# A change to a kernel

A Trainium2 kernel in raw Bass. Each change is traced through the code before it is run; then its result is given, and at the end why.

## The inputs

From the reference program:

~~~python
kernel_name = 'mk_hybrid_d1_jaxref_r8_30f164'
~~~

The reference program's inputs, by name, type and shape:

~~~text
L0_attn_a_x: float32 [8, 256, 128]
L0_attn_a_Qw: float32 [128, 128]
L0_attn_a_Kw: float32 [128, 128]
L0_attn_a_Vw: float32 [128, 128]
L0_attn_b_W_DQ: float32 [64, 8]
L0_attn_b_W_UQ: float32 [8, 64]
L0_attn_b_W_DKV: float32 [128, 8]
L0_attn_b_W_UKV: float32 [16, 128]
L0_attn_b_W_QR: float32 [64, 8]
L0_attn_b_W_KR: float32 [64, 8]
L0_attn_b_W_O: float32 [8, 8]
L0_attn_b_q_norm_w: float32 [8]
L0_attn_b_k_norm_w: float32 [8]
L0_ffn_ln1_g: float32 [128]
L0_ffn_ln1_b: float32 [128]
L0_ffn_ln2_g: float32 [128]
L0_ffn_ln2_b: float32 [128]
L0_ffn_wq: float32 [128, 128]
L0_ffn_bq: float32 [128]
L0_ffn_wk: float32 [128, 128]
L0_ffn_bk: float32 [128]
L0_ffn_wv: float32 [128, 128]
L0_ffn_bv: float32 [128]
L0_ffn_wo: float32 [128, 128]
L0_ffn_bo: float32 [128]
L0_ffn_gate_w: float32 [128, 8]
L0_ffn_gate_b: float32 [8]
L0_ffn_w1: float32 [8, 128, 512]
L0_ffn_b1: float32 [8, 512]
L0_ffn_w2: float32 [8, 512, 128]
L0_ffn_b2: float32 [8, 128]
~~~

## The kernel

This version passes the check below. Parts that the changes do not touch are left out, as marked.

~~~python
from contextlib import ExitStack
import concourse.bass as bass
from concourse import mybir
F32 = mybir.dt.float32
BF16 = mybir.dt.bfloat16
I32 = mybir.dt.int32
ALU = mybir.AluOpType
ACT = mybir.ActivationFunctionType
AX_X = mybir.AxisListType.X
P = 128
B, S = 8, 256
T = B * S
NT = T // P
CH = 512
NC = T // CH
H, DH = 16, 8
E, F = 8, 512
FC = F // P
NR = NT + E - 1
SHIFT = P - 2
NX = 8
WARM = 16
DENSE = 12
SLOTS = 3
SLOT = H * S
LN_EPS = 1e-5
RMS_EPS = 1.1920929e-07
NEG = -1e30
ONES16 = 0x3F803F80
HEAD_SCALE = DH ** -0.5
PB = P * S
QPARTS = 5
GC = 8 * DH + 8
def at_least(eng, sem, count):
    if isinstance(count, int) and count <= 0:
        return
    eng.wait_ge(sem, count)
def hybrid_block_kernel(nc, a, out):
    ctx = ExitStack()
    with ctx:
        ctx.enter_context(nc.allow_non_contiguous_dma("small weights are laid out on load"))
        def sb(name, shape, dt=F32):
            return ctx.enter_context(nc.sbuf_tensor(name, shape, dt))
        def sems(prefix, names):
            each = {n: ctx.enter_context(nc.semaphore(prefix + "_" + n)) for n in names.split()}
            return each
        q_parts = nc.dram_tensor("q_parts", (B, QPARTS, P * S), BF16, kind="Internal")
        k_parts = nc.dram_tensor("k_parts", (B, 3, P * S), BF16, kind="Internal")
        hat_rows = [nc.dram_tensor(f"hat_rows{i}", (T, P), F32, kind="Internal") for i in range(2)]
        moe_out = nc.dram_tensor("moe_out", (T + NR * P, P), F32, kind="Internal")
        X = sb("X", [P, T])
        HAT = sb("HAT", [P, T])
        U = sb("U", [P, T])
        V = sb("V", [P, T])
        XT = sb("XT", [P, T])
        QP = sb("QP", [P, 3 * T], BF16)
        KP = sb("KP", [P, 3 * T], BF16)
        QS = sb("QS", [P, SLOTS * SLOT], BF16)
        KS = sb("KS", [P, SLOTS * SLOT], BF16)
        VP = sb("VP", [P, 2 * H * 32])
        PR = sb("PR", [P, 8 * CH])
        OT = sb("OT", [P, S])
        OTOK = sb("OTOK", [P, S])
        RC = sb("RC", [P, S])
        RES, RES2 = (sb(n, [P, 2 * CH]) for n in ("RES", "RES2"))
        MN = sb("MN", [P, 2 * 2 * 8])
        MHI = sb("MHI", [8, 2 * S], BF16)
        MLO = sb("MLO", [8, 2 * S], BF16)
        W1 = sb("W1", [P, E * F])
        W2 = sb("W2", [P, E * F])
        B1C = sb("B1C", [P, E * FC])
        B2R = sb("B2R", [P, E * P])
        wa = {n: sb("a_" + n, [P, P]) for n in ("Qw", "Kw", "Vw")}
        WN = RES[:, 0:2 * P]
        WQ, WK, WV, WO = (sb(n, [P, P]) for n in ("WQ", "WK", "WV", "WO"))
        GW = sb("GW", [P, E])
        GBR = sb("GBR", [P, E])
        BVR = sb("BVR", [P, P])
        BOR = sb("BOR", [P, P])
        COLS = sb("COLS", [P, 8])
        BQ, BK, G1, BE1, G2, BE2, QNW, KNW = (COLS[:, i:i + 1] for i in range(8))
        EPS = sb("EPS", [P, 2])
        TABLE = sb("TABLE", [P, 1])
        BDQK = sb("BDQK", [P, 2 * P])
        BDQ, BDK = BDQK[:, 0:P], BDQK[:, P:2 * P]
        BDG, BDV, BDO = (sb(n, [P, P]) for n in ("BDG", "BDV", "BDO"))
        SMALL = sb("SMALL", [P, 64])
        IDF = sb("IDF", [P, P])
        IDB = sb("IDB", [P, P], BF16)
        MSK = sb("MSK", [P, 2 * P], BF16)
        MSKT = sb("MSKT", [P, P], BF16)
        TRI = sb("TRI", [P, P], BF16)
        ONB = sb("ONB", [P, P], BF16)
        SELT = sb("SELT", [P, GC])
        BLK = sb("BLK", [P, P])
        BLKP = sb("BLKP", [P, P])
        BLKO = sb("BLKO", [P, P])
        REV = sb("REV", [P, E])
        J128 = sb("J128", [P, NT])
        I24 = sb("I24", [P, NR])
        IOTA = sb("IOTA", [P, P])
        COL = sb("COL", [P, 1])
        DUMP = sb("DUMP", [P, NR])
        ST = sb("ST", [P, NT * 6])
        tok = {n: sb("t_" + n, [P, NT]) for n in ("a", "b", "mean", "var", "std", "rstd", "c", "rt", "nm", "rs")}
        R = {n: RES[:, i * P:(i + 1) * P] for i, n in enumerate(("lg", "eq", "hot", "cnt", "s0", "s1", "slot"))}
        HOTB = sb("HOTB", [P, NT * E], BF16)
        RT_ = {n: sb("r_" + n, [P, E]) for n in ("n", "m0", "m1", "base")}
        TOP = sb("TOP", [P, NT])
        SLF = sb("SLF", [P, NT])
        SLOTI = sb("SLOTI", [P, NT], I32)
        CMP = RC[:, 0:NR * E]
        EXF = sb("EXF", [P, NR])
        EXI = sb("EXI", [P, NR], I32)
        IDS = sb("IDS", [P, NR], I32)
        HII = sb("HII", [P, NT], I32)
        HIF, LOF = (sb(n, [P, NT]) for n in ("HIF", "LOF"))
        GIDS = sb("GIDS", [P, NR], I32)
        GF, EF = (sb(n, [P, NR]) for n in ("GF", "EF"))
        SUMS = sb("SUMS", [P, 3 * NR])
        bank = [ctx.enter_context(nc.psum_tensor(f"bank{i}", [P, CH], F32)) for i in range(8)]
        QT = PR[:, 4 * S:4 * S + T]
        KT = U
        PA = PR[:, 0:2 * S]
        PT = PR[:, 2 * S:4 * S]
        SQ, TOK = ([PR[:, o + i * CH:o + (i + 1) * CH] for i in range(n)] for o, n in ((0, 2), (2 * CH, 3)))
        MS, SD, INV = ([PR[:, 7 * CH + o + i * 64:7 * CH + o + (i + 1) * 64] for i in range(2)] for o in (0, P, 2 * P))
        KW, KK = PR[:, 5 * CH:6 * CH], PR[:, 6 * CH:7 * CH]
        TWS = V
# ... lines 130 to 135 left out
        GATH = XT
        RAW = [RES[:, g * S:(g + 1) * S] for g in range(2)]
        ld = sems("ld", "x wa wb ffn blk small moe b1")
        cst = sems("cst", "pool dve ones")
        ph = sems("phase", "pe act dve pool sp")
        step = sems("step", "dve act")
        norm_names = "var std hat xt_ps xt "
        parts_names = " qa ka r2 q_done parts0 parts1 parts2 parts3"
        pa = sems("a", norm_names + "q_ps k_ps v_ps q_ev k_ev v_ev b1_ps scored maxed exped pt_ps pt o_ps done")
        core_names = ("qk_in0 qk_in1 qk_ready scored maxed m_t m_hi m_lo shift0 shift1 st exped pv v_padded raw0 raw1 selected "
                      "inverted normed turned o_t projected added")
        ffn_names = ("v_var v_std v_hat v_xt_ps v_xt logits hot prefix slots experts "
                     "split tile1 slot1 sums gids ids x_t x_tb w1 up mid relu down y xu back0 back1 back2 back3 done")
        s_pre = sems("p", norm_names + "var2 std2 q_ps k_ps v_ps v_ev u0 qk_ps sq ms sd scaled turned g_ps kw kk" + parts_names)
        s_core = sems("c", core_names)
        s_post = sems("e", ffn_names)
        routed = [sems(f"rows{i}", "stored out0 out1 out2 out3 " + " ".join(f"in{j}" for j in range(NX))) for i in range(2)]
# ... lines 153 to 155 left out
        FFN, ATTN_B = "ffn", "attention b"
        LAYERS = (FFN, ATTN_B, FFN)
        EARLY = 12
        s_out = ctx.enter_context(nc.semaphore("s_out"))
        counts = {"dve": 0, "act": 0}
        def dve_then(dve, ins):
            counts["dve"] += 1
            ins.then_inc(step["dve"], 1)
            dve.wait_ge(step["dve"], counts["dve"])
        def phase_end(eng, own, k):
            eng.drain().then_inc(own, 1)
            for other in (ph["pe"], ph["act"], ph["dve"], ph["pool"], ph["sp"]):
                if other is not own:
                    eng.wait_ge(other, k)
        def clear(eng, phase):
            for sem in phase.values():
                eng.sem_clear(sem)
        def tile_(buf, t, n=1):
            return buf[:, t * P:(t + n) * P]
        def hat_(t):
            return tile_(HAT, t)
        def stats(dve, src, t):
            return dve.bn_stats(ST[:, 6 * t:6 * t + 6], tile_(src, t))
        def part(buf, c, i):
            return buf[:, 6 * c * S:6 * (c + 1) * S].rearrange("p (b i s) -> p b i s", i=3, s=S)[:, :, i, :]
        def halves(x):
            return x.rearrange("p (b s) -> p b s", s=S)
        def ln_variance(dve, s, src, first, lo, hi):
            for t in range(first, hi):
                last = stats(dve, src, t)
            if first < hi:
                dve_then(dve, last)
            st = ST[:, 6 * lo:6 * hi].rearrange("p (t k) -> p t k", k=6)
            me, ve, mo, vo = (st[:, :, i] for i in (1, 2, 4, 5))
            ta, tb, mean, var = (tok[n][:, lo:hi] for n in ("a", "b", "mean", "var"))
            dve.tensor_tensor(ta, me, mo, ALU.subtract)
            dve.tensor_tensor(tb, ve, vo, ALU.add)
            dve_then(dve, dve.tensor_tensor(mean, me, mo, ALU.add))
# ... lines 194 to 198 left out
        def ln_scale(dve, s, twice, lo, hi, k):
            ta, tb, var, rstd = (tok[n][:, lo:hi] for n in ("a", "b", "var", "rstd"))
            dve.wait_ge(s["std"], k)
            dve_then(dve, dve.reciprocal(rstd, tok["std"][:, lo:hi]))
            if twice:
                dve_then(dve, dve.tensor_tensor(ta, var, rstd, ALU.mult))
                dve.tensor_tensor(ta, ta, rstd, ALU.mult).then_inc(s["var2"], 1)
                dve.wait_ge(s["std2"], 1)
                dve_then(dve, dve.reciprocal(tb, tok["c"][:, lo:hi]))
                dve_then(dve, dve.tensor_tensor(tok["rt"][:, lo:hi], tb, rstd, ALU.mult))
        def ln_hat(dve, s, src, twice, lo, hi):
            mean, scale = tok["mean"], tok["rt" if twice else "rstd"]
            for t in range(lo, hi):
                dve.tensor_scalar(hat_(t), tile_(src, t), mean[:, t:t + 1], scale[:, t:t + 1],
                                  ALU.subtract, ALU.mult).then_inc(s["hat"], 1)
        def ln_dve(dve, s, src, twice, first=0):
            ln_variance(dve, s, src, first, 0, NT)
            ln_scale(dve, s, twice, 0, NT, 1)
            ln_hat(dve, s, src, twice, 0, NT)
        def deviation(act, s, lo, hi, k):
            act.wait_ge(s["var"], k)
            act.activation(tok["std"][:, lo:hi], tok["var"][:, lo:hi], ACT.Sqrt, bias=EPS[:, 0:1]).then_inc(s["std"], 1)
        def ln_act(act, s, twice):
            act.activation(TABLE[:, :], EPS[:, 0:1], ACT.Sqrt)
            deviation(act, s, 0, NT, 1)
            if twice:
                act.wait_ge(s["var2"], 1)
                act.activation(tok["c"][:, :], tok["a"][:, :], ACT.Sqrt, bias=EPS[:, 0:1]).then_inc(s["std2"], 1)
        def warm(pe, n, bk=7):
            for _ in range(n):
                pe.matmul(bank[bk][:, 0:S], IDB[:, :], MSK[:, :], start=True, stop=True)
        def dense(pe, n, bk):
            for _ in range(n):
                pe.matmul(bank[bk][:, :], IDB[:, :], QP[:, 0:CH], start=True, stop=True)
        def transpose_chunk(pe, s, c):
            pe.wait_ge(s["hat"], 4 * c + 4)
            for i in range(4):
                last = pe.transpose(bank[c][:, i * P:(i + 1) * P], hat_(4 * c + i), IDF[:, :])
            last.then_inc(s["xt_ps"], 1)
        def transpose_pe(pe, s):
            warm(pe, WARM)
            for c in range(NC):
                transpose_chunk(pe, s, c)
        def transpose_act(act, s, gain=None, bias=None, chunks=range(NC)):
            for c in chunks:
                act.wait_ge(s["xt_ps"], c + 1)
                dst = XT[:, c * CH:(c + 1) * CH]
                if gain is None:
                    act.activation(dst, bank[c][:, :], ACT.Copy).then_inc(s["xt"], 1)
                else:
                    act.activation(dst, bank[c][:, :], ACT.Identity, scale=gain, bias=bias).then_inc(s["xt"], 1)
        def attn_a_pe(pe):
# ... lines 251 to 269 left out
            pe.wait_ge(ld["b1"], 16)
            pe.transpose(bank[6][:, 0:E * FC], B1R, IDF[0:E * FC, 0:E * FC]).then_inc(s["b1_ps"], 1)
            for step_ in range(NT + 2):
                t = step_
                if t < NT:
# ... lines 275 to 277 left out
                    pe.matmul(bank[t % 2][:, w - P:w], IDB[:, :], MSK[:, 0:P], start=False, stop=True)\
                        .then_inc(s["scored"], 1)
                t = step_ - 1
                if 0 <= t < NT:
                    pe.wait_ge(s["exped"], t + 1)
                    at_least(pe, s["pt"], t - 1)
                    for k in range(t % 2 + 1):
# ... lines 285 to 296 left out
        def attn_a_act(act):
# ... lines 298 to 301 left out
            for c in range(NC):
                act.wait_ge(s["q_ps"], c + 1)
                act.activation(QT[:, c * CH:(c + 1) * CH], bank[4 + c % 2][:, :], ACT.Copy).then_inc(s["q_ev"], 1)
                act.wait_ge(s["v_ps"], c + 1)
                act.activation(V[:, c * CH:(c + 1) * CH], bank[c][:, :], ACT.Copy).then_inc(s["v_ev"], 1)
            act.activation(TABLE[:, :], EPS[:, 0:1], ACT.Exp)
            act.wait_ge(s["b1_ps"], 1)
            act.activation(B1C[:, :], bank[6][:, 0:E * FC], ACT.Copy)
            for t in range(NT + 1):
                w = (t % 2 + 1) * P
                if t < NT:
                    act.wait_ge(s["maxed"], t + 1)
                    at_least(act, s["pt_ps"], t - 1)
                    act.activation(PA[:, (t % 2) * S:(t % 2) * S + w], bank[t % 2][:, 0:w], ACT.Exp,
                                   bias=tok["nm"][:, t:t + 1], scale=float(P) ** -0.5,
                                   accum_out=tok["rs"][:, t:t + 1]).then_inc(s["exped"], 1)
                t, w = t - 1, ((t - 1) % 2 + 1) * P
                if t >= 0:
                    act.wait_ge(s["pt_ps"], t + 1)
                    at_least(act, s["o_ps"], t - 1)
                    act.activation(PT[:, (t % 2) * S:(t % 2) * S + w], bank[2 + t % 2][:, 0:w], ACT.Copy)\
                        .then_inc(s["pt"], 1)
        def attn_a_dve(dve):
# ... lines 325 to 330 left out
            for step_ in range(NT + 2):
                t = step_
                if t < NT:
                    w = (t % 2 + 1) * P
                    dve.wait_ge(s["scored"], t + 1)
                    dve_then(dve, dve.tensor_reduce(out=tok["a"][:, t:t + 1], in_=bank[t % 2][:, 0:w], axis=AX_X,
                                                    op=ALU.max))
                    dve.tensor_scalar(tok["nm"][:, t:t + 1], tok["a"][:, t:t + 1], -(float(P) ** -0.5), None,
                                      ALU.mult).then_inc(s["maxed"], 1)
                t = step_ - 2
                if 0 <= t < NT:
# ... lines 342 to 345 left out
                    if t:
                        dve.wait_ge(s["done"], t)
                        stats(dve, X, t - 1)
        def slot_of(b):
            return (b % SLOTS) * SLOT
        def core_pe(pe, s, causal, wout):
            def scores(b, n):
                if n == 0 and isinstance(b, int):
                    pe.wait_ge((s["qk_in0"], s["qk_in1"])[b], 96)
                elif n == 0:
                    pe.wait_ge(s["qk_ready"], b + 1)
                at_least(pe, s["maxed"], 16 * b + n - 1)
                dst = bank[n % 2]
                for qt in range(2):
                    w = P if causal and qt == 0 else S
                    d = dst[:, qt * S:qt * S + w]
                    last = pe.matmul(d, QS[0:SHIFT, bass.ds(slot_of(b) + n * S + qt * P, P)],
                                     KS[0:SHIFT, bass.ds(slot_of(b) + n * S, w)], start=True, stop=not causal)
                    if causal:
                        last = pe.matmul(d[:, w - P:w], IDB[:, :], MSK[:, 0:P], start=False, stop=True)
                last.then_inc(s["scored"], 1)
            def shifted(b, n):
                if n == 0:
                    pe.wait_ge(s["shift0"], 32 * (b + 1))
                if n == 8:
                    pe.wait_ge(s["shift1"], 32 * (b + 1))
                at_least(pe, s["exped"], 16 * b + n - 1)
                dst = bank[2 + n % 2]
                for kt in range(2):
                    lo = P if causal and kt else 0
                    d = dst[:, kt * S:kt * S + S - lo]
                    last = pe.matmul(d, KS[:, bass.ds(slot_of(b) + n * S + kt * P, P)],
                                     QS[:, bass.ds(slot_of(b) + n * S + lo, S - lo)],
                                     start=True, stop=not causal)
                    if causal:
                        last = pe.matmul(d[:, 0:P], IDB[:, :], MSKT[:, :], start=False, stop=True)
                last.then_inc(s["st"], 1)
            def maxima(b, u):
                pe.wait_ge(s["maxed"], 16 * b + 8 * u + 8)
                at_least(pe, s["m_lo"], 2 * b + u)
                for qt in range(2):
                    last = pe.transpose(bank[5][0:8, u * S + qt * P:u * S + (qt + 1) * P],
                                        MN[:, u * 16 + qt * 8:u * 16 + qt * 8 + 8], IDF[:, :])
                last.then_inc(s["m_t"], 1)
            def values(b, q, kt):
                if kt == 0:
                    pe.wait_ge(s["exped"], 16 * b + 4 * q + 4)
                    pe.wait_ge(s["v_padded"], 4 * b + q + 1)
                if kt == 0 and q == 0:
                    at_least(pe, s["raw0"], b)
                if kt == 0 and q == 2:
                    at_least(pe, s["raw1"], b)
                lo = P if causal and kt else 0
                for j in range(4):
                    h, n = 4 * j + q, 4 * q + j
                    last = pe.matmul(bank[4 if q < 2 else 7][32 * j:32 * j + 32, lo:S],
                                     VP[:, (kt * H + h) * 32:(kt * H + h + 1) * 32],
                                     PR[:, (n % 8) * CH + kt * S:(n % 8) * CH + kt * S + S - lo],
                                     start=(q % 2 == 0 and kt == 0), stop=(q % 2 == 1 and kt == 1))
                if kt == 1:
                    last.then_inc(s["pv"], 1)
            def select(b, k):
                g, qt = k // 2, k % 2
                if k == 0:
                    pe.wait_ge(s["raw0"], b + 1)
                    at_least(pe, s["added"], b)
                if k == 2:
                    pe.wait_ge(s["raw1"], b + 1)
                o = (2 * qt + g) * GC
                last = pe.matmul(bank[6][:, o:o + GC], RAW[g][:, qt * P:(qt + 1) * P], SELT[:, :], start=True, stop=True)
                if k == 3:
                    last.then_inc(s["selected"], 1)
            def turn(b):
                pe.wait_ge(s["normed"], b + 1)
                for qt in range(2):
                    last = pe.transpose(bank[6][:, qt * P:(qt + 1) * P], OTOK[:, qt * P:(qt + 1) * P], IDF[:, :])
                last.then_inc(s["turned"], 1)
            def project(b):
                pe.wait_ge(s["o_t"], b + 1)
                for i in range(2):
                    last = pe.matmul(bank[6][:, i * P:(i + 1) * P], OT[:, i * P:(i + 1) * P], wout[:, :],
                                     start=True, stop=True)
                last.then_inc(s["projected"], 1)
            def batch(b, now, before, last_):
                for n in range(H):
                    if now:
                        scores(b, n)
                    if before:
                        shifted(b - 1, n)
                    if n == 0 and before and not last_ and not causal:
                        dense(pe, DENSE, 7)
                    q, odd = n // 4, n % 2
                    if odd and q == 0 and last_:
                        values(b - 2, 3, n // 2)
                    if odd and q > 0 and before:
                        values(b - 1, q - 1, n // 2 % 2)
                    if n == 1 and before:
                        maxima(b - 1, 1)
                    if n == 9 and now:
                        maxima(b, 0)
                    if n in (5, 6, 7, 8) and last_:
                        select(b - 2, n - 5)
                    if n == 11 and last_:
                        turn(b - 2)
                    if n == 12 and last_ and not before and not causal:
                        transpose_chunk(pe, post_ln, 0)
                        warm(pe, WARM // 2, 1)
                    if n == 14 and last_:
                        project(b - 2)
# ... lines 455 to 457 left out
            if causal:
                for i in range(2):
                    pe.matmul(bank[i][:, P:S], IDB[:, :], MSK[:, P:2 * P], start=True, stop=True)
            pe.wait_ge(s_pre["q_done"], 2 * NC)
            batch(0, True, False, False)
            batch(1, True, True, False)
            with pe.Fori(2, B) as b:
                batch(b, True, True, True)
            batch(B, False, True, True)
            batch(B + 1, False, False, True)
        def core_act(act, s, causal):
            def exps(b, n):
                act.wait_ge(s["st"], 16 * b + n + 1)
                if n % 4 == 0:
                    at_least(act, s["pv"], 4 * b + n // 4 - 1)
                w = CH - P if causal else CH
                act.activation(PR[:, (n % 8) * CH:(n % 8) * CH + w], bank[2 + n % 2][:, 0:w], ACT.Exp,
                               scale=HEAD_SCALE).then_inc(s["exped"], 1)
            def high(b, u):
                act.wait_ge(s["m_t"], 2 * b + u + 1)
                at_least(act, s["shift1"] if u else s["shift0"], 32 * b)
                act.activation(MHI[:, u * S:(u + 1) * S], bank[5][0:8, u * S:(u + 1) * S], ACT.Copy)\
                    .then_inc(s["m_hi"], 1)
            def raw(b, g):
                act.wait_ge(s["pv"], 4 * b + 2 * g + 2)
                at_least(act, s["selected"], b)
                act.activation(RAW[g], bank[7 if g else 4][:, 0:S], ACT.Copy).then_inc(s["raw1" if g else "raw0"], 1)
            def o_turned(b):
                act.wait_ge(s["turned"], b + 1)
                at_least(act, s["projected"], b)
                act.activation(OT[:, :], bank[6][:, 0:S], ACT.Copy).then_inc(s["o_t"], 1)
            def batch(b, now, before, last_):
                for n in range(H):
                    if before:
                        exps(b - 1, n)
                    if n == 2 and before:
                        high(b - 1, 1)
                    if n == 4 and last_:
                        raw(b - 2, 1)
                    if n == 12 and last_:
                        o_turned(b - 2)
                    if n == 10 and now:
                        high(b, 0)
                    if n == 13 and before:
                        raw(b - 1, 0)
            act.activation(TABLE[:, :], EPS[:, 0:1], ACT.Exp)
            batch(0, True, False, False)
            batch(1, True, True, False)
            with act.Fori(2, B) as b:
                batch(b, True, True, True)
            batch(B, False, True, True)
            if not causal:
                deviation(act, post_ln, 0, EARLY, 1)
            batch(B + 1, False, False, True)
        def core_dve(dve, s, acc):
            def maximum(b, n):
                dve.wait_ge(s["scored"], 16 * b + n + 1)
                if n % 8 == 0:
                    at_least(dve, s["m_t"], 2 * b - 1 + n // 8)
                u = n // 8
                o = MN[:, u * 16:(u + 1) * 16].rearrange("p (t n) -> p t n", n=8)[:, :, n % 8]
                dve.tensor_reduce(out=o, in_=bank[n % 2][:, :].rearrange("p (t k) -> p t k", k=S), axis=AX_X,
                                  op=ALU.max, negate=True).then_inc(s["maxed"], 1)
            def low(b, u):
                dve.wait_ge(s["m_hi"], 2 * b + u + 1)
                at_least(dve, s["shift1"] if u else s["shift0"], 32 * b)
                dve.tensor_tensor(MLO[:, u * S:(u + 1) * S], bank[5][0:8, u * S:(u + 1) * S],
                                  MHI[:, u * S:(u + 1) * S], ALU.subtract).then_inc(s["m_lo"], 1)
            def picked(lo, n):
                return bank[6][:, 0:4 * GC].rearrange("p (x c) -> p x c", c=GC)[:, :, lo:lo + n]
            def invert(b):
                dve.wait_ge(s["selected"], b + 1)
                dve.reciprocal(RC[:, 0:32].rearrange("p (x h) -> p x h", h=8), picked(8 * DH, 8)).then_inc(s["inverted"], 1)
            def divide(b):
                dve.wait_ge(s["inverted"], b + 1)
                at_least(dve, s["turned"], b)
                rec = RC[:, 0:32].rearrange("p (x h o) -> p x h o", h=8, o=1).to_broadcast([P, 4, 8, DH])
                dve.tensor_tensor(OTOK[:, :].rearrange("p (x h d) -> p x h d", h=8, d=DH),
                                  picked(0, 8 * DH).rearrange("p x (h d) -> p x h d", d=DH), rec, ALU.mult)\
                    .then_inc(s["normed"], 1)
            def add(b):
                dve.wait_ge(s["projected"], b + 1)
                d = acc[:, bass.ds(b * S, S)]
                dve.tensor_tensor(d, d, bank[6][:, 0:S], ALU.add).then_inc(s["added"], 1)
            def batch(b, now, before, last_):
                for n in range(H):
                    if now:
                        maximum(b, n)
                    if n == 3 and before:
                        low(b - 1, 1)
                    if n == 4 and not now and before:
                        dve.wait_ge(s["added"], EARLY // 2)
                        if acc is U:
                            ln_variance(dve, post_ln, U, 0, 0, EARLY)
                        else:
                            for t in range(EARLY):
                                stats(dve, X, t)
                    if n in (0, 13) and acc is U and last_ and not before:
                        if n == 0:
                            ln_scale(dve, post_ln, False, 0, EARLY, 1)
                        lo, hi = ((0, 4), (4, EARLY))[n // 13]
                        ln_hat(dve, post_ln, U, False, lo, hi)
                    if n == 9 and last_:
                        invert(b - 2)
                        divide(b - 2)
                    if n == 11 and now:
                        low(b, 0)
                    if n == 15 and last_:
                        add(b - 2)
            batch(0, True, False, False)
            batch(1, True, True, False)
            if acc is U:
                dve.wait_ge(s_pre["u0"], NT + 1)
            with dve.Fori(2, B) as b:
                batch(b, True, True, True)
            batch(B, False, True, True)
            batch(B + 1, False, False, True)
        def core_pool(pool, s, inner):
            def pad(b):
                src = V[:, bass.ds(b * S, S)].rearrange("p (k j r d) -> p k j r d", k=2, j=4, r=4)
                dst = VP[:, :].rearrange("p (k j r c) -> p k j r c", k=2, j=4, r=4)
                for r in range(4):
                    at_least(pool, s["pv"], 4 * b - 3 + r)
                    o = 16 * (r % 2)
                    pool.tensor_copy(dst[:, :, :, r, o:o + DH], src[:, :, :, r, :]).then_inc(s["v_padded"], 1)
            pool.wait_ge(s_pre["v_ev"], NC)
            pad(0)
            if inner:
                inner_residual(pool, s_pre)
            with pool.Fori(1, B) as b:
                pad(b)
        def core_sp(sp, s, parts):
            def store_parts(c):
                sp.wait_ge(s_pre["q_done"], 2 * (c + 1))
                sp.dma_start(bass.AP(k_parts, 6 * c * PB, [[S, P], [PB, 6], [1, S]]),
                             KP[:, 6 * c * S:6 * (c + 1) * S].rearrange("p (x s) -> p x s", s=S)).then_inc(parts[c], 16)
                for b in (2 * c, 2 * c + 1):
                    for first, n in ((0, 3), (3, 2)):
                        sp.dma_start(bass.AP(q_parts, (QPARTS * b + first) * PB, [[S, P], [PB, n], [1, S]]),
                                     QP[:, 3 * b * S:(3 * b + n) * S].rearrange("p (i s) -> p i s", s=S))\
                            .then_inc(parts[c], 16)
            def load(b):
                sp.wait_ge(parts[b // 2], 80)
                at_least(sp, s["st"], 16 * (b - SLOTS + 1))
                sem, o = (s["qk_in0"], s["qk_in1"])[b % 2], slot_of(b)
                for i in range(3):
                    rows = slice(3 * DH * i, 3 * DH * (i + 1))
                    sp.dma_start(QS[rows, o:o + SLOT],
                                 bass.AP(q_parts, (QPARTS * b + i) * PB, [[SLOT, 3 * DH], [1, SLOT]])).then_inc(sem, 16)
                    sp.dma_start(KS[rows, o:o + SLOT],
                                 bass.AP(k_parts, 3 * b * PB, [[SLOT, 3 * DH], [1, SLOT]])).then_inc(sem, 16)
            def ready(b):
                sp.wait_ge((s["qk_in0"], s["qk_in1"])[b % 2], 96 * (b // 2 + 1))
                sp.sem_inc(s["qk_ready"], 1)
            def shift(b, u):
                sp.wait_ge(s["m_lo"], 2 * b + u + 1)
                o = slot_of(b) + u * 8 * S
                for row, m in ((SHIFT, MHI), (SHIFT + 1, MLO)):
                    sp.dma_start(QS[row:row + 1, o:o + 8 * S].rearrange("o (n t) -> o n t", t=S),
                                 m[:, u * S:(u + 1) * S]).then_inc(s["shift1"] if u else s["shift0"], 16)
            for c in range(NC):
                store_parts(c)
                if c == 0:
                    load(0)
                if c == 2:
                    load(1)
            ready(0)
            for b in range(B + 1):
                if 1 <= b < B - 1:
                    load(b + 1)
                if b >= 1:
                    shift(b - 1, 1)
                if b < B:
                    shift(b, 0)
                if b + 1 < B:
                    ready(b + 1)
        def rest(c, i):
            return halves((RES, RES2)[c % 2][:, i * CH:(i + 1) * CH])
        def second_part(act, s, c, i):
            act.wait_ge(s["r2"], 2 * c + i + 1)
            act.activation(part((QP, KP)[i], c, 1), rest(c, i), ACT.Copy).then_inc(s["ka"], 1)
        def third_parts(pool, s):
            for c in range(NC):
                for i, buf in enumerate((QP, KP)):
                    pool.wait_ge(s["ka"], 2 * c + i + 1)
                    pool.tensor_tensor(part(buf, c, 2), rest(c, i), part(buf, c, 1),
                                       ALU.subtract).then_inc(s["q_done"], 1)
        def ffn_pre_pe(pe, s):
            warm(pe, WARM)
# ... lines 647 to 659 left out
        def ffn_pre_act(act, s):
            ln_act(act, s, True)
            for step_ in range(NC + 2):
# ... lines 663 to 665 left out
                if 0 <= c < NC:
                    for sem, bk, bias, buf in ((s["q_ps"], 4, BQ, QP), (s["k_ps"], 6, BK, KP)):
                        act.wait_ge(sem, c + 1)
                        act.activation(part(buf, c, 0), halves(bank[bk + c % 2][:, :]), ACT.Identity, bias=bias)\
                            .then_inc(s["qa"], 1)
# ... lines 671 to 674 left out
        def ffn_pre_dve(dve, s, first):
            ln_dve(dve, s, X, True, first)
            for c in range(NC):
                for i, (bk, bias, buf) in enumerate(((4, BQ, QP), (6, BK, KP))):
                    dve.wait_ge(s["qa"], 2 * c + i + 1)
                    at_least(dve, s["q_done"], 2 * (c - 2) + i + 1)
                    dve.scalar_tensor_tensor(out=rest(c, i), in0=halves(bank[bk + c % 2][:, :]),
                                             scalar=bias, in1=part(buf, c, 0), op0=ALU.add, op1=ALU.subtract)\
                        .then_inc(s["r2"], 1)
                dve.wait_ge(s["v_ps"], c + 1)
# ... lines 685 to 688 left out
        def inner_residual(pool, s):
            for t in range(NT):
                pool.wait_ge(s["hat"], t + 1)
                pool.tensor_scalar(tile_(U, t), hat_(t), tok["c"][:, t:t + 1], None, ALU.mult)\
                    .then_inc(s["u0"], 1)
            pool.wait_ge(s["u0"], NT)
            u = U[:, :].rearrange("p (t n) -> p t n", n=P)
            pool.tensor_tensor(u, u, BOR[:, :].rearrange("p (o n) -> p o n", o=1).to_broadcast([P, NT, P]), ALU.add)\
                .then_inc(s["u0"], 1)
        def expert_reg(eng, i):
            return eng.value_load(EXI[0:1, i:i + 1], min_val=0, max_val=E - 1)
        def ffn_post_pe(pe, s, rows, first_layer):
            def logits(t):
                pe.wait_ge(s["v_xt"], t // 4 + 1)
                return pe.matmul(bank[4][:, t * E:(t + 1) * E], tile_(XT, t), GW[:, :], start=True, stop=True)
# ... lines 704 to 728 left out
            for k in range(NR + 2):
                i = k
                if i < NR:
                    pe.wait_ge(rows[f"in{i % NX}"], 16 * (i // NX + 1))
                    at_least(pe, s["x_tb"], i - 1)
                    pe.transpose(bank[i % 2][:, 0:P], XS[i % NX], IDF[:, :]).then_inc(s["x_t"], 1)
                i = k - 1
                if 0 <= i < NR:
# ... lines 737 to 766 left out
        def ffn_post_dve(dve, s, rows, first_layer, last_layer):
# ... lines 768 to 771 left out
            def te(buf):
                return buf.rearrange("p (t e) -> p t e", e=E)
            def over_t(row):
                return row.rearrange("p (o e) -> p o e", o=1).to_broadcast([P, NT, E])
            def over_e(col):
                return col.rearrange("p (t o) -> p t o", o=1).to_broadcast([P, NT, E])
# ... lines 778 to 842 left out
            dve_then(dve, dve.scalar_tensor_tensor(out=EF[:, :], in0=some, scalar=-1.0, in1=DUMP[:, :],
                                                   op0=ALU.add, op1=ALU.mult))
            dve.tensor_tensor(IDS[:, :], GF[:, :], EF[:, :], ALU.subtract).then_inc(s["ids"], 1)
            dve.wait_ge(s["experts"], 1)
            if first_layer:
# ... lines 848 to 851 left out
            def first_weights(i):
                at_least(dve, s["up"], i - 1)
                dve.tensor_copy(W1S[i % 2], W1[:, bass.ds(expert[i] * F, F)]).then_inc(s["w1"], 1)
# ... lines 855 to 888 left out
            def fetch(i):
                at_least(pool, s["x_t"], i - NX + 1)
                pool.indirect_dma_start(XS[i % NX], None, bass.AP(hr, 0, [[P, T], [1, P]]),
                                        bass.IndirectOffsetOnAxis(GIDS[:, i:i + 1], 0)).then_inc(rows[f"in{i % NX}"], 16)
# ... lines 893 to 920 left out
        def b_small_pe(pe):
            pe.wait_ge(prep["repeated"], 1)
            pe.matmul(bank[7][:, 0:P], TWS[0:64, 0:P], TWS[0:64, P:2 * P], start=True, stop=True)
            pe.matmul(bank[7][:, P:2 * P], TWS[:, 2 * P:3 * P], TWS[:, 3 * P:4 * P], start=True, stop=True)
            pe.matmul(bank[7][:, 2 * P:3 * P], TWS[0:64, 4 * P:5 * P], TWS[0:64, 5 * P:6 * P], start=True, stop=True)
            pe.matmul(bank[7][:, 3 * P:4 * P], TWS[:, 2 * P:3 * P], TWS[:, 6 * P:7 * P], start=True, stop=True)\
                .then_inc(prep["product"], 1)
        GROUPS = NT // 2
        QKB, VB = (7, 0, 3), (1, 2)
        def b_pre_pe(pe, s):
            transpose_pe(pe, s)
            for step_ in range(GROUPS + 3):
                g = step_
                c = g // 2
                if g < GROUPS:
                    pe.wait_ge(s["xt"], 2 if c == 0 else NC)
                    at_least(pe, s["scaled"], g - 2)
                    for i in range(2):
# ... lines 939 to 966 left out
        def b_pre_act(act, s):
            ln_act(act, s, False)
            transpose_act(act, s)
            for step_ in range(GROUPS + 5):
# ... lines 971 to 981 left out
                if step_ % 2 == 0 and 0 <= c < NC:
                    act.wait_ge(s["v_ps"], c + 1)
                    act.activation(V[:, c * CH:(c + 1) * CH], bank[VB[c % 2]][:, :], ACT.Copy).then_inc(s["v_ev"], 1)
                c = (step_ - 6) // 2
                if step_ % 2 == 0 and 0 <= c < NC:
# ... lines 987 to 994 left out
                if step_ % 2 and 0 <= c < NC:
                    act.wait_ge(s["kk"], c + 1)
                    act.activation(part(KP, c, 0), halves(KK), ACT.Copy).then_inc(s["qa"], 1)
                    second_part(act, s, c, 0)
        def b_small_dve(dve):
            def tiled(dst, src, by_head, n):
                rep = src.rearrange("p (o d) -> p o d", o=1) if by_head else src.rearrange("p (d o) -> p d o", o=1)
                shape = [n, H, DH] if by_head else [n, DH, H]
                view = dst.rearrange("p (a b) -> p a b", b=shape[2])
                return dve.tensor_copy(view, rep.to_broadcast(shape))
# ... lines 1005 to 1018 left out
        def b_pre_dve(dve, s, first):
            ln_dve(dve, s, X, False, first)
            def by_head(x):
                return x.rearrange("p (y n) -> p y n", n=H)
            for step_ in range(GROUPS + 4):
# ... lines 1024 to 1039 left out
                if step_ % 2 == 0 and 0 <= c < NC:
# ... lines 1041 to 1047 left out
                    dve.scalar_tensor_tensor(out=rest(c, 0), in0=halves(bank[4][:, :]), scalar=QNW,
                                             in1=part(QP, c, 0), op0=ALU.mult, op1=ALU.subtract).then_inc(s["r2"], 1)
                c = (step_ - 5) // 2
                if step_ % 2 and 0 <= c < NC:
# ... lines 1052 to 1055 left out
        def parts_of(p):
            return (p["parts0"], p["parts1"], p["parts2"], p["parts3"])
        block = ctx.enter_context(nc.Block())
        @block.sync
        def _(sp):
# ... lines 1061 to 1064 left out
            def column(dst, name, dims, first=0):
                sp.dma_start(dst, bass.AP(a[name].tensor, first, dims)).then_inc(ld["small"], 16)
            def repeated(dst, name, n, sem):
                sp.dma_start(dst, bass.AP(a[name].tensor, 0, [[0, P], [1, n]])).then_inc(sem, 16)
            for dst, name in ((WN[:, 0:P], "wq"), (WN[:, P:2 * P], "wk"), (WV[:, :], "wv")):
                sp.dma_start(dst, a[name]).then_inc(ld["ffn"], 16)
# ... lines 1071 to 1120 left out
            def done(ins, k=1):
                nonlocal built
                ins.then_inc(cst["pool"], 1)
                built += 1
                if k:
                    pool.wait_ge(cst["pool"], built)
            def where(buf, pattern, cm, base, op, fill):
                done(pool.affine_select(out=buf, in_=buf, compare_op=op, fill=fill, base=base, pattern=pattern,
                                        channel_multiplier=cm))
# ... lines 1130 to 1236 left out
_A, _B, _FF = "L0_attn_a_", "L0_attn_b_", "L0_ffn_"
_NAMES = {n: _A + n for n in ("x", "Qw", "Kw", "Vw")}
# ... lines 1239 to 1241 left out
def kernel(**inputs):
# ... lines 1243 to 1247 left out
    for short, name in _NAMES.items():
        arr = np.ascontiguousarray(inputs[name])
        arrays[f"in_{short}"] = arr
        args[short] = nc.dram_tensor(f"in_{short}", arr.shape, mybir.dt.from_np(arr.dtype), kind="ExternalInput").ap()
    out = nc.dram_tensor("out_x", (B, S, P), F32, kind="ExternalOutput").ap()
# ... lines 1253 to 1256 left out
~~~

## The check

Each version is built for the chip and then run in the instruction-level simulator with its race detector on. The run must end, and the outputs must be finite and agree with the reference within bounds. A version can fail by a data race, a semaphore race, a deadlock, NaN or inf, wrong values, a read of memory that it has not written, or a refusal by the build. The simulator fills memory that was never written with NaN and refuses most reads of bytes that still belong to an earlier tile. The race detector takes semaphore waits and drains, with what follows from them, as order. Queue order serves between TensorE's matmuls and transposes, except in the row-tile case below; on another engine it does not order a compute instruction's write after an earlier compute instruction's read, whatever the distance. It also counts as data races, when nothing orders them, two engines on one PSUM bank and 32-partition quadrant, reads included; two matmuls from different row tiles of one tiling mode into one bank and quadrant; and two Pool instructions in which different Q7 cores both read or both write the same 16 partitions, the cores being counted from each operand's start partition. A wait on an engine's compute instruction covers its earlier compute instructions. Most reads of SBUF or PSUM bytes last written under another tensor's name are refused, padding included.

## Change 1, to the kernel above

~~~diff
--- before.py
+++ after.py
@@ -64,8 +64,8 @@
         RC = sb("RC", [P, S])
         RES, RES2 = (sb(n, [P, 2 * CH]) for n in ("RES", "RES2"))
         MN = sb("MN", [P, 2 * 2 * 8])
-        MHI = sb("MHI", [8, 2 * S], BF16)
-        MLO = sb("MLO", [8, 2 * S], BF16)
+        MHL = sb("MHL", [P, 2 * 2 * 16], BF16)
+        MT = sb("MT", [16, 2 * S], BF16)
         W1 = sb("W1", [P, E * F])
         W2 = sb("W2", [P, E * F])
         B1C = sb("B1C", [P, E * FC])
@@ -142,7 +142,7 @@
         norm_names = "var std hat xt_ps xt "
         parts_names = " qa ka r2 q_done parts0 parts1 parts2 parts3"
         pa = sems("a", norm_names + "q_ps k_ps v_ps q_ev k_ev v_ev b1_ps scored maxed exped pt_ps pt o_ps done")
-        core_names = ("qk_in0 qk_in1 qk_ready scored maxed m_t m_hi m_lo shift0 shift1 st exped pv v_padded raw0 raw1 selected "
+        core_names = ("qk_in0 qk_in1 qk_in2 scored maxed m_hi m_lo m_t m_out shift0 shift1 st exped pv v_padded raw0 raw1 selected "
                       "inverted normed turned o_t projected added")
         ffn_names = ("v_var v_std v_hat v_xt_ps v_xt logits hot prefix slots experts "
                      "split tile1 slot1 sums gids ids x_t x_tb w1 up mid relu down y xu back0 back1 back2 back3 done")
@@ -350,10 +350,8 @@
             return (b % SLOTS) * SLOT
         def core_pe(pe, s, causal, wout):
             def scores(b, n):
-                if n == 0 and isinstance(b, int):
-                    pe.wait_ge((s["qk_in0"], s["qk_in1"])[b], 96)
-                elif n == 0:
-                    pe.wait_ge(s["qk_ready"], b + 1)
+                if n == 0:
+                    pe.wait_ge(s[f"qk_in{b % SLOTS}"], 96 * (b // SLOTS + 1))
                 at_least(pe, s["maxed"], 16 * b + n - 1)
                 dst = bank[n % 2]
                 for qt in range(2):
@@ -366,9 +364,9 @@
                 last.then_inc(s["scored"], 1)
             def shifted(b, n):
                 if n == 0:
-                    pe.wait_ge(s["shift0"], 32 * (b + 1))
+                    pe.wait_ge(s["shift0"], 16 * (b + 1))
                 if n == 8:
-                    pe.wait_ge(s["shift1"], 32 * (b + 1))
+                    pe.wait_ge(s["shift1"], 16 * (b + 1))
                 at_least(pe, s["exped"], 16 * b + n - 1)
                 dst = bank[2 + n % 2]
                 for kt in range(2):
@@ -381,11 +379,12 @@
                         last = pe.matmul(d[:, 0:P], IDB[:, :], MSKT[:, :], start=False, stop=True)
                 last.then_inc(s["st"], 1)
             def maxima(b, u):
-                pe.wait_ge(s["maxed"], 16 * b + 8 * u + 8)
-                at_least(pe, s["m_lo"], 2 * b + u)
+                pe.wait_ge(s["m_lo"], 2 * b + u + 1)
+                at_least(pe, s["m_out"], 2 * b + u)
                 for qt in range(2):
-                    last = pe.transpose(bank[5][0:8, u * S + qt * P:u * S + (qt + 1) * P],
-                                        MN[:, u * 16 + qt * 8:u * 16 + qt * 8 + 8], IDF[:, :])
+                    o = u * S + qt * P
+                    last = pe.transpose(bank[5][:, :].bitcast(BF16)[0:16, o:o + P],
+                                        MHL[:, u * 32 + qt * 16:u * 32 + qt * 16 + 16], IDB[:, :])
                 last.then_inc(s["m_t"], 1)
             def values(b, q, kt):
                 if kt == 0:
@@ -439,9 +438,9 @@
                         values(b - 2, 3, n // 2)
                     if odd and q > 0 and before:
                         values(b - 1, q - 1, n // 2 % 2)
-                    if n == 1 and before:
+                    if n == 2 and before:
                         maxima(b - 1, 1)
-                    if n == 9 and now:
+                    if n == 10 and now:
                         maxima(b, 0)
                     if n in (5, 6, 7, 8) and last_:
                         select(b - 2, n - 5)
@@ -461,7 +460,7 @@
             pe.wait_ge(s_pre["q_done"], 2 * NC)
             batch(0, True, False, False)
             batch(1, True, True, False)
-            with pe.Fori(2, B) as b:
+            for b in range(2, B):
                 batch(b, True, True, True)
             batch(B, False, True, True)
             batch(B + 1, False, False, True)
@@ -473,11 +472,16 @@
                 w = CH - P if causal else CH
                 act.activation(PR[:, (n % 8) * CH:(n % 8) * CH + w], bank[2 + n % 2][:, 0:w], ACT.Exp,
                                scale=HEAD_SCALE).then_inc(s["exped"], 1)
-            def high(b, u):
+            def shift(b, u):
+                shifted_in = s["shift1"] if u else s["shift0"]
                 act.wait_ge(s["m_t"], 2 * b + u + 1)
-                at_least(act, s["shift1"] if u else s["shift0"], 32 * b)
-                act.activation(MHI[:, u * S:(u + 1) * S], bank[5][0:8, u * S:(u + 1) * S], ACT.Copy)\
-                    .then_inc(s["m_hi"], 1)
+                at_least(act, shifted_in, 16 * b)
+                act.activation(MT[:, u * S:(u + 1) * S], bank[5][:, :].bitcast(BF16)[0:16, u * S:(u + 1) * S], ACT.Copy)\
+                    .then_inc(s["m_out"], 1)
+                act.wait_ge(s["m_out"], 2 * b + u + 1)
+                o = slot_of(b) + u * 8 * S
+                act.dma_start(QS[SHIFT:SHIFT + 2, o:o + 8 * S].rearrange("o (n t) -> o n t", t=S),
+                              MT[:, u * S:(u + 1) * S]).then_inc(shifted_in, 16)
             def raw(b, g):
                 act.wait_ge(s["pv"], 4 * b + 2 * g + 2)
                 at_least(act, s["selected"], b)
@@ -490,20 +494,20 @@
                 for n in range(H):
                     if before:
                         exps(b - 1, n)
-                    if n == 2 and before:
-                        high(b - 1, 1)
+                    if n == 3 and before:
+                        shift(b - 1, 1)
                     if n == 4 and last_:
                         raw(b - 2, 1)
                     if n == 12 and last_:
                         o_turned(b - 2)
-                    if n == 10 and now:
-                        high(b, 0)
+                    if n == 11 and now:
+                        shift(b, 0)
                     if n == 13 and before:
                         raw(b - 1, 0)
             act.activation(TABLE[:, :], EPS[:, 0:1], ACT.Exp)
             batch(0, True, False, False)
             batch(1, True, True, False)
-            with act.Fori(2, B) as b:
+            for b in range(2, B):
                 batch(b, True, True, True)
             batch(B, False, True, True)
             if not causal:
@@ -513,16 +517,22 @@
             def maximum(b, n):
                 dve.wait_ge(s["scored"], 16 * b + n + 1)
                 if n % 8 == 0:
-                    at_least(dve, s["m_t"], 2 * b - 1 + n // 8)
+                    at_least(dve, s["m_lo"], 2 * b - 1 + n // 8)
                 u = n // 8
                 o = MN[:, u * 16:(u + 1) * 16].rearrange("p (t n) -> p t n", n=8)[:, :, n % 8]
                 dve.tensor_reduce(out=o, in_=bank[n % 2][:, :].rearrange("p (t k) -> p t k", k=S), axis=AX_X,
                                   op=ALU.max, negate=True).then_inc(s["maxed"], 1)
+            def half_of(u, i):
+                return MHL[:, u * 32:(u + 1) * 32].rearrange("p (t i n) -> p t i n", i=2, n=8)[:, :, i, :]
+            def maxima_of(u):
+                return MN[:, u * 16:(u + 1) * 16].rearrange("p (t n) -> p t n", n=8)
+            def high(b, u):
+                dve.wait_ge(s["maxed"], 16 * b + 8 * u + 8)
+                at_least(dve, s["m_t"], 2 * b - 1 + u)
+                dve.tensor_copy(half_of(u, 0), maxima_of(u)).then_inc(s["m_hi"], 1)
             def low(b, u):
                 dve.wait_ge(s["m_hi"], 2 * b + u + 1)
-                at_least(dve, s["shift1"] if u else s["shift0"], 32 * b)
-                dve.tensor_tensor(MLO[:, u * S:(u + 1) * S], bank[5][0:8, u * S:(u + 1) * S],
-                                  MHI[:, u * S:(u + 1) * S], ALU.subtract).then_inc(s["m_lo"], 1)
+                dve.tensor_tensor(half_of(u, 1), maxima_of(u), half_of(u, 0), ALU.subtract).then_inc(s["m_lo"], 1)
             def picked(lo, n):
                 return bank[6][:, 0:4 * GC].rearrange("p (x c) -> p x c", c=GC)[:, :, lo:lo + n]
             def invert(b):
@@ -543,7 +553,9 @@
                 for n in range(H):
                     if now:
                         maximum(b, n)
-                    if n == 3 and before:
+                    if n == 0 and before:
+                        high(b - 1, 1)
+                    if n == 1 and before:
                         low(b - 1, 1)
                     if n == 4 and not now and before:
                         dve.wait_ge(s["added"], EARLY // 2)
@@ -560,7 +572,9 @@
                     if n == 9 and last_:
                         invert(b - 2)
                         divide(b - 2)
-                    if n == 11 and now:
+                    if n == 8 and now:
+                        high(b, 0)
+                    if n == 9 and now:
                         low(b, 0)
                     if n == 15 and last_:
                         add(b - 2)
@@ -568,7 +582,7 @@
             batch(1, True, True, False)
             if acc is U:
                 dve.wait_ge(s_pre["u0"], NT + 1)
-            with dve.Fori(2, B) as b:
+            for b in range(2, B):
                 batch(b, True, True, True)
             batch(B, False, True, True)
             batch(B + 1, False, False, True)
@@ -584,7 +598,7 @@
             pad(0)
             if inner:
                 inner_residual(pool, s_pre)
-            with pool.Fori(1, B) as b:
+            for b in range(1, B):
                 pad(b)
         def core_sp(sp, s, parts):
             def store_parts(c):
@@ -599,38 +613,22 @@
             def load(b):
                 sp.wait_ge(parts[b // 2], 80)
                 at_least(sp, s["st"], 16 * (b - SLOTS + 1))
-                sem, o = (s["qk_in0"], s["qk_in1"])[b % 2], slot_of(b)
+                sem, o = s[f"qk_in{b % SLOTS}"], slot_of(b)
                 for i in range(3):
                     rows = slice(3 * DH * i, 3 * DH * (i + 1))
                     sp.dma_start(QS[rows, o:o + SLOT],
                                  bass.AP(q_parts, (QPARTS * b + i) * PB, [[SLOT, 3 * DH], [1, SLOT]])).then_inc(sem, 16)
                     sp.dma_start(KS[rows, o:o + SLOT],
                                  bass.AP(k_parts, 3 * b * PB, [[SLOT, 3 * DH], [1, SLOT]])).then_inc(sem, 16)
-            def ready(b):
-                sp.wait_ge((s["qk_in0"], s["qk_in1"])[b % 2], 96 * (b // 2 + 1))
-                sp.sem_inc(s["qk_ready"], 1)
-            def shift(b, u):
-                sp.wait_ge(s["m_lo"], 2 * b + u + 1)
-                o = slot_of(b) + u * 8 * S
-                for row, m in ((SHIFT, MHI), (SHIFT + 1, MLO)):
-                    sp.dma_start(QS[row:row + 1, o:o + 8 * S].rearrange("o (n t) -> o n t", t=S),
-                                 m[:, u * S:(u + 1) * S]).then_inc(s["shift1"] if u else s["shift0"], 16)
-            for c in range(NC):
+            store_parts(0)
+            load(0)
+            load(1)
+            store_parts(1)
+            load(2)
+            for c in range(2, NC):
                 store_parts(c)
-                if c == 0:
-                    load(0)
-                if c == 2:
-                    load(1)
-            ready(0)
-            for b in range(B + 1):
-                if 1 <= b < B - 1:
-                    load(b + 1)
-                if b >= 1:
-                    shift(b - 1, 1)
-                if b < B:
-                    shift(b, 0)
-                if b + 1 < B:
-                    ready(b + 1)
+            for b in range(SLOTS, B):
+                load(b)
         def rest(c, i):
             return halves((RES, RES2)[c % 2][:, i * CH:(i + 1) * CH])
         def second_part(act, s, c, i):
~~~

### Trace

1. Hunks in diff order.
   - `MHI`/`MLO` [8, 512] bf16 become `MHL` [128, 64] and `MT` [16, 512] bf16.
   - Semaphores: `qk_ready` goes; `qk_in2` and `m_out` come.
   - `scores` waits on `qk_in{b % 3}`; `shifted` counts 16 per batch instead of 32.
   - `maxima` transposes bf16 `MHL` into a bf16 view of bank 5, at n = 2 and n = 10.
   - ACT gains `shift` (copy to `MT`, then one DMA to `QS` rows 126:128) at n = 3 and n = 11.
   - DVE gains `high`; `low` now reads SBUF; they run at n = 0/1 and n = 8/9.
   - The PE, ACT, DVE and Pool `Fori` loops become Python loops.
   - SP loses `ready` and `shift`, and its loads are reordered.

2. Layout. `half_of(u, i)` views 32 columns as `(t i n)` with 2·2·8 = 32. `MHL[:, u*32 + qt*16 : +16]` therefore holds, for t = qt, hi heads 0..7 and then lo heads 0..7. Its transpose gives 16 rows, row i*8 + n. The destination `QS[126:128]` viewed as [2, 8, 256] walks row i, then n, then t. `MT` [16, 256] has the same order and 4096 elements. Hi lands on row 126 and lo on row 127, as before.

3. Is the bf16 transpose into PSUM legal? Its output starts at o = 0, 128, 256, 384 bf16 elements, each 4-byte aligned, with 128 contiguous elements. The Trainium skill's PSUM page says 2-byte transposes write pairs as whole words, and each element keeps its address when every pair is an aligned word. That holds. The largest byte is 512·2 = 1024, inside the 2 KiB bank. Input, identity `IDB` and output are all bf16. ACT only reads the narrow view, which that page allows, and its bf16 write goes to SBUF. Clearing of written-bits in bank 5 harms nothing: no printed core matmul accumulates there.

4. Bank 5 conflicts. `maxima(b,u)` waits `m_out >= 2b+u`, the count after every earlier ACT copy. ACT's copy waits `m_t >= 2b+u+1`. For (0,0) there is no earlier copy; for (0,1) the wait is 1; for (7,1) it is 15. PE writes and ACT reads alternate, and DVE no longer reads bank 5.

5. `MN` and `MHL` reuse. `maximum(b,0)` waits `m_lo >= 2b-1`, which covers `low(b-1,0)`; `maximum(b,8)` waits 2b, covering `low(b-1,1)`. For b = 3 these are 5 and 6. DVE emits lows as (0,0), (0,1), (1,0) and so on, so the counts match. `high(b,u)` waits `maxed >= 16b+8u+8` for its read of `MN`, and `m_t >= 2b-1+u`, the completed transposes of (b-1,u). `low` waits `m_hi >= 2b+u+1` before reading the hi half, and inherits the `m_t` wait for its write. The first reads of `MHL` by PE wait `m_lo`, so all 32 columns of that half are written.

6. `MT` and the DMA. ACT's copy waits `shifted_in >= 16b`: one DMA of 16 per batch and half, so (b-1,u) has fully landed. It then waits `m_out >= 2b+u+1` before issuing the DMA, so queue order is not relied on. Only one DMA is outstanding per semaphore. PE waits 16(b+1) at n = 0 or 8 of batch b+1: 16 first, 128 last. Could `shift(b+1,0)` add to the count before PE's wait for b? It follows `exps(b,11)`, which needs `shifted(b,11)`, which is after that wait.

7. Could the DMA overwrite `QS` rows still being read? Slot b % 3 was last read at rows 126–127 by `shifted(b-3)`. ACT has waited `st` for `exps(b-1,11)` by then. `scores` reads only `0:SHIFT`, so it does not touch these rows. Earlier initialisation, partly in unseen lines, precedes PE's scores and reaches ACT through scored, maxed, m_lo and m_t.

8. Is the DMA shape acceptable? The destination has three dims [2, 8, 256] and the source two [16, 256]. Previously the ranks already differed, but [1, 8, 256] collapses to [8, 256], so the old form proves less. Dim 0 is the partition on both sides, and later destination dims stay inside the row, satisfying the DMA page's rule. The counts agree, and each 256-element run is contiguous. A builder test for equal dims is not visible, so this remains a residual uncertainty.

9. Loads. Each `load(b)` makes six DMAs, 96 on `qk_in{b%3}`. PE waits 96·(b//3+1): b = 0, 3, 6 want 96, 192, 288 on `qk_in0`; b = 7 wants 288 on `qk_in1`. `load(b)` for b ≥ 3 waits `st >= 16(b-2)`: 16 for b = 3, 96 for b = 7. That means `shifted(b-3,15)` is done, so both the slot and PE's previous wait on that semaphore are past. `parts[c]` receives 5·16 = 80. Loads 0 and 1 follow store 0; load 2 follows store 1; later loads follow all stores. The stores wait only on `q_done`, so moving loads 1 and 2 earlier creates no cycle. Aliases in lines 130–135 are unseen.

10. Deadlock in a middle batch b. DVE does `maximum(b,0)`, `high(b-1,1)`, `maximum(b,1)`, `low(b-1,1)`; both scores are issued before PE's `maxima` at n = 2. ACT's `shift(b-1,1)` at n = 3 needs that `maxima` and `exps(b-1,3)`. PE reaches `shifted(b-1,8)` later and needs that DMA and `exps(b-1,6)`. At n = 9, DVE runs `invert`/`divide` before `low(b,0)`; `selected` comes from PE n = 8. PE's `maxima(b,0)` at n = 10 then proceeds, and ACT's `shift(b,0)` at n = 11 follows. PE at n = 12 needs exps already issued.

11. Ends. In batch 0, PE runs scores with `maxima(0,0)` at n = 10, whose input comes from `maximum(0,0..7)`. In batch 8, `high(7,1)` needs `maxed >= 128`, already due from batch 7, and `shift1` reaches 128. DVE's wait for six additions is met by `add(5)` in batch 7.

12. Unrolling and clearing. All indices become ints, a form `batch(0)` and `batch(B)` already used. `SLOTS` arithmetic repeats every three batches. The new names sit in `s_core`, so a `clear` over that dictionary includes them; its call is unseen. PE has awaited every final qk and shift count, and ACT the final `m_out`. `MHI`, `MLO` and `qk_ready` have no remaining printed uses. SBUF use shrinks.

13. Weighing. No printed access is unordered and no wait lacks its increment. The riskiest new access is ACT's write of `QS[126:128]` from `MT`, closed by `act.wait_ge(s["m_out"], 2 * b + u + 1)` on the source and by `shift0`/`shift1` on PE's side. The main residual doubt is the builder's acceptance of the [2,8,256] against [16,256] transfer. The forecast is a pass.

Verdict before the run: it passes the check (chance of passing: 80 in 100).

### Result

The version passed the check. It also gave the right result on a Trainium2 chip.

## Why change 1 passed

A near version failed with a semaphore race:

~~~text
SemaphoreRace: SP (I-139) increments semaphore 166:c_qk_in0 from 96 to 112 and is not ordered after PE (I-7350)'s wait for it >= 96, which can be met by SP (I-119) (incremented it to 16), SP (I-120) (incremented it to 32), SP (I-121) (incremented it to 48), SP (I-122) (incremented it to 64), SP (I-123) (incremented it to 80), SP (I-124) (incremented it to 96) and also by SP (I-120) (incremented it to 32), SP (I-121) (incremented it to 48), SP (I-122) (incremented it to 64), SP (I-123) (incremented it to 80), SP (I-124) (incremented it to 96) and this update: on hardware the wait may pass after either.
~~~

From that version to this one:

~~~diff
--- before.py
+++ after.py
@@ -143,5 +143,5 @@
         parts_names = " qa ka r2 q_done parts0 parts1 parts2 parts3"
         pa = sems("a", norm_names + "q_ps k_ps v_ps q_ev k_ev v_ev b1_ps scored maxed exped pt_ps pt o_ps done")
-        core_names = ("qk_in0 qk_in1 scored maxed m_hi m_lo m_t m_out shift0 shift1 st exped pv v_padded raw0 raw1 selected "
+        core_names = ("qk_in0 qk_in1 qk_in2 scored maxed m_hi m_lo m_t m_out shift0 shift1 st exped pv v_padded raw0 raw1 selected "
                       "inverted normed turned o_t projected added")
         ffn_names = ("v_var v_std v_hat v_xt_ps v_xt logits hot prefix slots experts "
@@ -352,5 +352,5 @@
             def scores(b, n):
                 if n == 0:
-                    pe.wait_ge((s["qk_in0"], s["qk_in1"])[b % 2], 96 * (b // 2 + 1))
+                    pe.wait_ge(s[f"qk_in{b % SLOTS}"], 96 * (b // SLOTS + 1))
                 at_least(pe, s["maxed"], 16 * b + n - 1)
                 dst = bank[n % 2]
@@ -614,5 +614,5 @@
                 sp.wait_ge(parts[b // 2], 80)
                 at_least(sp, s["st"], 16 * (b - SLOTS + 1))
-                sem, o = (s["qk_in0"], s["qk_in1"])[b % 2], slot_of(b)
+                sem, o = s[f"qk_in{b % SLOTS}"], slot_of(b)
                 for i in range(3):
                     rows = slice(3 * DH * i, 3 * DH * (i + 1))
~~~

The place that could most easily break is the count on the load semaphores. `load(b)` waits `at_least(sp, s["st"], 16 * (b - SLOTS + 1))`, so for b ≥ 3 the load of batch b follows all of `shifted(b - 3)`, and with it PE's wait for batch b - 3. For b below 3 the threshold is not positive and no `st` wait is emitted.

In this version `sem, o = s[f"qk_in{b % SLOTS}"], slot_of(b)` gives one semaphore per slot. The previous user of `qk_in0` before batch 3 is batch 0; `load(3)` waits `st >= 16`, which follows `scores(0, 0)` and its wait for 96. The six DMAs of `load(3)` can then only serve the wait for 192.

The near version had two semaphores with `b % 2`. There `load(2)` also counts on `c_qk_in0`, and its `st` threshold is 16·0 = 0, so `at_least` emits no wait. The message names this: SP's I-139 raises 96 to 112 with no order after PE's wait for 96; as nothing orders it after the six increments which that wait counts either, the wait could be met by five of the first six increments plus this one, before one of batch 0's loads has landed. I-119 to I-124 are likely `load(0)` and I-139 the first DMA of `load(2)`.

The rule comes from the message; the DMA page gives the same hazard for two DMAs in flight that share a semaphore.

The trace in hindsight. The forecast was right. Step 9 decided it: `load(b)` for b ≥ 3 waits `st >= 16(b-2)`, so "both the slot and PE's previous wait on that semaphore are past". Recounted, b = 3 gives 16 and b = 7 gives 80.

Step 9 is false at "96 for b = 7": 16·(7 - 3 + 1) is 80. The ordering stands, since 80 covers `shifted(4, 15)`, and batch 4 is the previous user of `qk_in1`.

The result settles step 8's doubt, the build's acceptance of the [2, 8, 256] against [16, 256] transfer, and the left-out aliases of step 9, the initialisation of step 7 and the clear call of step 12 as far as this run goes.

To carry over. When loads are issued further ahead, check for each semaphore that the next load counting on it is ordered after the consumer's previous wait or after the increments which that wait counted; here reuse every `SLOTS` batches starts at `load(3)`, the first load with an `st` wait, while reuse every two starts at `load(2)`, which has none.
